# A change to a kernel

A Trainium2 kernel in raw Bass. Each change is traced through the code before it is run; then its result is given, and at the end why.

## The inputs

From the reference program:

~~~python
kernel_name = 'mk_sandwich_d1_jaxref_r8_a41854'
_drawn_inputs = setup_inputs
def setup_inputs(seed: int=0):
    np.random.seed(seed)
    _w = jnp.asarray
    def _L0_attn_setup():
        import jax, jax.numpy as jnp
        import numpy as np
        from jax import lax
        D_MODEL = 128
        STATE_DIM = 64
        BATCH = 4
        SEQ_LEN = 1024
        def _cayley_eigenvalues(a_params, n):
            half = n // 2
            a_full = jnp.zeros((n,), dtype=a_params.dtype)
            a_full = a_full.at[1:half + 1].set(a_params)
            a_full = a_full.at[half + 1:].set(-a_params[::-1][:n - half - 1])
            a_hat = jnp.fft.fft(a_full)
            omega = jnp.imag(a_hat)
            ones = jnp.ones_like(omega)
            num = lax.complex(ones, -omega)
            den = lax.complex(ones, omega)
            return num / den
        key = jax.random.key(seed)
        k1, k2, k3, k4 = jax.random.split(key, 4)
        u = jax.random.normal(k1, (BATCH, SEQ_LEN, D_MODEL), dtype=jnp.float32)
        a_params = jax.random.normal(k2, (STATE_DIM // 2,), dtype=jnp.float32) * 0.1
        B_w = jax.random.normal(k3, (STATE_DIM, D_MODEL), dtype=jnp.float32) / np.sqrt(D_MODEL)
        C_w = jax.random.normal(k4, (D_MODEL, STATE_DIM), dtype=jnp.float32) / np.sqrt(STATE_DIM)
        D = jnp.ones((D_MODEL,), dtype=jnp.float32)
        return {'u': u, 'a_params': a_params, 'B_w': B_w, 'C_w': C_w, 'D': D}
    _L0_attn_in = _L0_attn_setup()
    def _L0_ffn_setup():
        import jax, jax.numpy as jnp
        import numpy as np
        B, S, H = (2, 128, 128)
        E, F = (8, 512)
        GATE_TEMP = 0.1
        key = jax.random.key(seed)
        ks = jax.random.split(key, 6)
        s_h = 1.0 / np.sqrt(H)
        s_f = 1.0 / np.sqrt(F)
        return {'hidden_states': jax.random.normal(ks[0], (B, S, H), dtype=jnp.float32), 'w_router': jax.random.normal(ks[1], (H, E), dtype=jnp.float32) * s_h, 'w_gating': jax.random.normal(ks[2], (H, E), dtype=jnp.float32) * s_h, 'w_gate': jax.random.normal(ks[3], (E, H, F), dtype=jnp.float32) * s_h, 'w_up': jax.random.normal(ks[4], (E, H, F), dtype=jnp.float32) * s_h, 'w_down': jax.random.normal(ks[5], (E, F, H), dtype=jnp.float32) * s_f}
    _L0_ffn_in = _L0_ffn_setup()
    _d = {'L0_attn_u': _L0_attn_in['u'], 'L0_attn_a_params': _L0_attn_in['a_params'], 'L0_attn_B_w': _L0_attn_in['B_w'], 'L0_attn_C_w': _L0_attn_in['C_w'], 'L0_attn_D': _L0_attn_in['D'], 'L0_ffn_w_router': _L0_ffn_in['w_router'], 'L0_ffn_w_gating': _L0_ffn_in['w_gating'], 'L0_ffn_w_gate': _L0_ffn_in['w_gate'], 'L0_ffn_w_up': _L0_ffn_in['w_up'], 'L0_ffn_w_down': _L0_ffn_in['w_down']}
    _x0 = _d['L0_attn_u']
    _d['L0_attn_u'] = jax.random.normal(jax.random.fold_in(jax.random.key(seed), 1), (16, 512, 128), dtype=_x0.dtype)
    del _x0
    return _d
def setup_inputs(seed=0):
    import zlib
    import numpy as np
    out = dict(_drawn_inputs(seed))
    spreads = {'L0_attn_D': (1.0, 0.2)}
    factors = {}
    for name, (base, spread) in spreads.items():
        noise = np.random.default_rng([zlib.crc32(name.encode()), seed]).standard_normal(out[name].shape)
        drawn = base * np.exp(spread * noise) if base else spread * noise
        out[name] = jnp.asarray(drawn.astype(out[name].dtype))
    for name, factor in factors.items():
        out[name] = (out[name] * factor).astype(out[name].dtype)
    return out
~~~

## The kernel

This version passes the check below. Parts that the changes do not touch are left out, as marked.

~~~python
from contextlib import ExitStack
import numpy as np
import concourse.bass as bass
from concourse import mybir
P = 128
NCHUNK, SEQ, D = 16, 512, 128
NT = SEQ // P
NS = 64
E, F = 8, 512
NB = F // P
UNITS = E * NB
WCOLS = 3 * F
LAG = 4
RING = 5
GATE_SHARP = 10.0
PIECES = WCOLS // F
PE_PIECES = 9
STEP = 16
X_AT = {"load_x": 0, "stats_x": 4, "norm_x": 6, "scale_x_a": 9, "scale_x_b": 10, "block_x": 11, "hi_x": 16, "du": 17,
        "lo_x": 17, "bu": 19, "move_b": 19, "merge": 19, "enter_cos": 20, "enter_sin": 21, "scan": 22, "leave": 23,
        "move_sines": 24, "fold": 24, "hi_w": 25, "lo_w": 26, "c": 28, "y": 30, "block_y": 31}
Y_AT = {"stats_y": 6, "norm_y": 8, "z_a": 11, "z_b": 12, "residual": 12, "stats_x1": 14, "norm_x1": 15, "scale_x1_a": 18,
        "scale_x1_b": 19, "block_xe": 20, "hi_xe": 25, "lo_xe": 26, "logits": 28, "softmax": 29, "peak": 30, "silus": 31}
FIRST_X_AT = {"scale_x_a": 1, "scale_x_b": 2, "turn_x": 3, "hi_x": 4, "du": 4, "lo_x": 5, "bu": 7, "move_b": 7, "merge": 8, "enter_cos": 9, "enter_sin": 9, "scan": 10,
              "leave": 11, "move_sines": 12, "fold": 12, "hi_w": 13, "lo_w": 13, "c": 15, "y": 16}
FIRST_Y_AT = {"turn_y": 17, "stats_y": 17, "var_y": 18, "rstd_y": 18, "own_residual": 20, "stats_x1": 21, "var_x1": 22,
              "rstd_x1": 22, "shift_x1": 23, "scale_x1_a": 24, "scale_x1_b": 25, "turn_xe": 26, "hi_xe": 27, "lo_xe": 28,
              "logits": 29, "softmax": 30, "peak": 31}
SECOND_X_AT = {"stats_x": 5, "norm_x": 6, "scale_x_a": 11, "scale_x_b": 12, "block_x": 13, "hi_x": 18, "du": 19, "lo_x": 19,
               "bu": 22, "move_b": 22, "merge": 22, "enter_cos": 23, "enter_sin": 24, "scan": 25, "leave": 26, "move_sines": 27, "fold": 27, "hi_w": 28, "lo_w": 29, "c": 31}
LATE_Y_AT = {"y": 0, "block_y": 1}
OWN_AT = {"exps": 0, "products": 2, "weights": 3}
FIRST_OWN_AT = {"softmax": 1, "peak": 2, "silus": 3, "exps": 4, "products": 6, "weights": 7, "weigh": 11}
FIRST_HALF, SECOND_HALF = slice(0, SEQ // 2), slice(SEQ // 2, SEQ)
SECOND_OWN_AT = {"silus": 0, "exps": 1, "products": 2, "weights": 3}
FIN_AT = {"fin_turn": 7, "fin_stats": 13, "fin_norm": 18, "fin_a": 21, "fin_b": 22, "fin_add": 23}
def stages(b):
    if b == 0:
        return [(1, FIRST_X_AT), (1, FIRST_Y_AT), (2, SECOND_X_AT)]
    if b == 1:
        return [(2, LATE_Y_AT), (2, Y_AT), (3, X_AT)]
    return [(c, at) for c, at in ((b + 1, Y_AT), (b + 2, X_AT)) if c < NCHUNK]
LN_EPS = 1e-5
MIX_EPS = 1e-9
HALF = SEQ // 2
WARM = 5
LATE_SPLITS = (3, 4, 5, 8, 9, 11, 13, 14, 15, 17, 19, 21, 23, 26, 27)
SMALL = 32
PROJ = P + D + 2 * E
STORED = 16 * (D // SMALL)
X1S = 3
POOL_LO = (1, 3)
def on_pool(k):
    return k % 4 in POOL_LO
N_POOL_LO = sum(on_pool(k) for k in range(UNITS))
N_DVE_LO = UNITS - N_POOL_LO
def slot(c, k):
    return (UNITS * c + k) % RING
def lo_count(k):
    return sum(on_pool(j) == on_pool(k) for j in range(k + 1))
def build(nc, x_in, proj_in, angles_in, d_in, wgate_in, wup_in, wdown_in, out):
    f32, f32r = mybir.dt.float32, mybir.dt.float32r
    ALU, ACT, AX = mybir.AluOpType, mybir.ActivationFunctionType, mybir.AxisListType
    x_tok = x_in.rearrange("b (j p) d -> b p j d", p=P)
    out_tok = out.rearrange("b (j p) d -> b p j d", p=P)
    wdown_v = wdown_in.rearrange("e (b p) h -> e p b h", p=P)
    out_dram = nc.dram_tensor("out_scratch", [SEQ, D], f32, kind="Internal").ap()
    cw_dram = nc.dram_tensor("cw_scratch", [2, E, SEQ], f32, kind="Internal").ap()
    xn_dram = nc.dram_tensor("xn_scratch", [D, SEQ], f32, kind="Internal").ap()
    y_dram = nc.dram_tensor("y_scratch", [SEQ, D], f32, kind="Internal").ap()
    xe_dram = nc.dram_tensor("xe_scratch", [D, SEQ], f32, kind="Internal").ap()
    with ExitStack() as ctx:
        def sb(name, shape, dt=f32):
            return ctx.enter_context(nc.sbuf_tensor(name, shape, dt))
        def ps(name):
            return ctx.enter_context(nc.psum_tensor(name, [P, SEQ], f32))
        def sem(name):
            return ctx.enter_context(nc.semaphore(name))
        ident = sb("ident", [P, P])
        half = sb("half", [P, 2 * NT])
        pair_mean = sb("pair_mean", [P, 2 * NT, 2])
        stats13 = sb("stats13", [P, 2 * NT, 6])
        mv2 = sb("mv2", [P, NT, 2])
        minus = sb("minus", [P, P], f32r)
        angles = sb("angles", [NS // 2, P + 1])
        d_col = sb("d_col", [P, 1])
        w_hi, w_lo = sb("w_hi", [P, E, WCOLS], f32r), sb("w_lo", [P, E, WCOLS], f32r)
        stage = sb("stage", [P, 2, WCOLS])
        xe_hi, xe_lo = sb("xe_hi", [P, 2, SEQ], f32r), sb("xe_lo", [P, 2, SEQ], f32r)
        gate = sb("gate", [P, 2, SEQ])
        hid = sb("hid", [P, RING, SEQ])
        hid_hi, hid_lo = sb("hid_hi", [P, RING, SEQ], f32r), sb("hid_lo", [P, RING, SEQ], f32r)
        cw_b = sb("cw_b", [P, 4, SEQ])
        y_part = sb("y_part", [P, 2, SEQ])
        acc = sb("acc", [P, 2, SEQ])
        act_hi, act_lo = sb("act_hi", [P, SEQ], f32r), sb("act_lo", [P, SEQ], f32r)
        x_sb, xn = sb("x_sb", [P, 2, NT, D]), sb("xn", [P, NT, D])
        y_sb = sb("y_sb", [P, SEQ])
        v_sb, sum_sb = sb("v_sb", [P, SEQ]), sb("sum_sb", [P, SEQ])
# ... lines 100 to 136 left out
        cw_stored, cw_spread = sem("cw_stored"), [sem(f"cw_spread{i}") for i in range(4)]
# ... lines 138 to 141 left out
        parts_ready, sines_moved = sem("parts_ready"), sem("sines_moved")
# ... lines 143 to 145 left out
        bu_ready, w_ready, mixed_ready, y_ready = sem("bu_ready"), sem("w_ready"), sem("mixed_ready"), sem("y_ready")
# ... lines 147 to 149 left out
        logits_ready, raw_read, lg_ready, silus_ready = sem("logits_ready"), sem("raw_read"), sem("lg_ready"), sem("silus_ready")
        cw_ready, cw_t_ready, gate_scaled = sem("cw_ready"), sem("cw_t_ready"), sem("gate_scaled")
        x_stat, x_link, x_rstd, x1n_ready = sem("x_stat"), sem("x_link"), sem("x_rstd"), sem("x1n_ready")
        x_blocked, x_stored, xt_loaded = sem("x_blocked"), sem("x_stored"), sem("xt_loaded")
# ... lines 154 to 170 left out
        def lo_home(n):
            return (g_ps[0], u_ps[0], y_ps[0])[n % 3]
        diag = y_sb[:, 0:D]
        y_home = (n_ps, u_ps[1], m_ps, g_ps[1])
        SOFT_LINKS, ADDS = 8, E - 1
        LAST_LO_POOL, LAST_LO_DVE = UNITS - 2, UNITS - 1
        def for_chunks(body):
            for c in range(NCHUNK):
                body(c, c % 2, c == 0, c == NCHUNK - 1)
        block = ctx.enter_context(nc.Block())
        @block.sync
        def _(sp):
            def load_x(c):
                if c >= 2:
                    sp.wait_ge(x1_ready, c - 1)
                sp.dma_start(x_sb[:, c % 2], x_tok[c]).then_inc(x_loaded[c % 2], 16)
# ... lines 187 to 192 left out
            def load_expert(e):
                s = e % 2
                wait_staged(e, 0)
                sp.dma_start(stage[:, s, 0:F], wgate_in[e]).then_inc(w_loaded[s][0], 16)
                wait_staged(e, 1)
                sp.dma_start(stage[:, s, F:2 * F], wup_in[e]).then_inc(w_loaded[s][1], 16)
                wait_staged(e, 2)
                sp.dma_start(stage[:, s, 2 * F:].rearrange("p (b h) -> p b h", b=NB),
                             wdown_v[e]).then_inc(w_loaded[s][2], 16)
            def store_cw(c, par):
                sp.wait_ge(cw_t_ready, c + 1)
                sp.dma_start(cw_dram[par], cw_t[0:E, :]).then_inc(cw_stored, 16)
            def spread_cw(c, par, e, first):
# ... lines 206 to 211 left out
            def to_tokens(dram, src, done):
                blocks = dram.rearrange("(b c) (a r) -> a c b r", c=SMALL, r=SMALL)
                for a in range(D // SMALL):
                    sp.dma_start(blocks[a], src[a * SMALL:(a + 1) * SMALL, :].rearrange("c (b r) -> c b r", r=SMALL)
                                 ).then_inc(done, 16)
            def to_features(dram, src, done):
                blocks = dram.rearrange("(a r) (j b c) -> b r j a c", r=SMALL, j=NT, c=SMALL)
                for b in range(P // SMALL):
                    sp.dma_start(blocks[b], src[b * SMALL:(b + 1) * SMALL, :].rearrange("r (j a c) -> r j a c", j=NT, c=SMALL)
                                 ).then_inc(done, 16)
            def store_fin(c):
                sp.wait_ge(fin_turned, c + 1)
                if c > 0:
                    sp.wait_ge(fin_loaded, 16 * c)
                to_tokens(out_dram, acc_t, fin_stored)
            def load_fin(c):
                sp.wait_ge(fin_stored, STORED * (c + 1))
                if c > 0:
                    sp.wait_ge(fin_z, c)
                sp.dma_start(ffn[:], out_dram.rearrange("(j p) d -> p j d", p=P)).then_inc(fin_loaded, 16)
            def store_x_blocks(c):
                sp.wait_ge(x_blocked, c - 1)
                if c > 2:
                    sp.wait_ge(xt_loaded, 16 * (c - 2))
                to_features(xn_dram, mix_t, x_stored)
            def load_x_feat(c):
                sp.wait_ge(x_stored, STORED * (c - 1))
                if c > 2:
                    sp.wait_ge(act_lo_ready, 2 * c - 3)
                    sp.wait_ge(du_ready, c - 1)
                if c > 3:
                    sp.wait_ge(xe_lo_ready, c - 1)
                sp.dma_start(feat[:], xn_dram).then_inc(xt_loaded, 16)
            def store_y_blocks(c):
                sp.wait_ge(y_blocked, c - 1)
                if c > 2:
                    sp.wait_ge(y_loaded, 16 * (c - 2))
                to_tokens(y_dram, mix_t, y_stored)
            def load_y_tok(c):
                sp.wait_ge(y_stored, STORED * (c - 1))
                if c > 2:
                    sp.wait_ge(z_ready, c - 2)
                sp.dma_start(y_tok[:], y_dram.rearrange("(j p) d -> p j d", p=P)).then_inc(y_loaded, 16)
            def store_xe_blocks(c):
                sp.wait_ge(xe_blocked, c - 1)
                if c > 2:
                    sp.wait_ge(xet_loaded, 16 * (c - 2))
                to_features(xe_dram, acc_t, xe_stored)
            def load_xe_feat(c):
                sp.wait_ge(xe_stored, STORED * (c - 1))
                if c + 1 < NCHUNK:
                    sp.wait_ge(act_lo_ready, 2 * c + 1)
                    sp.wait_ge(du_ready, c + 1)
                sp.dma_start(feat[:], xe_dram).then_inc(xet_loaded, 16)
            def store_out(c):
                sp.wait_ge(fin_ready, c + 1)
                sp.dma_start(out_tok[c], o_sb[:]).then_inc(out_free, 16)
            sp.dma_start(angles[:], angles_in).then_inc(angle_loaded, 16)
            load_x(0)
            sp.dma_start(proj, proj_in).then_inc(small_loaded, 16)
            sp.dma_start(d_col[:], d_in).then_inc(small_loaded, 16)
            for e in range(2):
                load_expert(e)
            load_x(1)
            for e in range(2, 5):
                load_expert(e)
            def body(c, par, first, last):
                if c != 1 and c + 2 < NCHUNK:
                    load_x(c + 2)
                store_cw(c, par)
                for e in range(E):
                    spread_cw(c, par, e, first)
                    if e == 3 and not first:
                        store_fin(c - 1)
                        load_fin(c - 1)
                    if e == 3 and first:
                        load_expert(5)
                    if e == 4 and first:
                        load_expert(6)
                    if e == 4 and c + 2 < NCHUNK:
                        store_x_blocks(c + 2)
                        load_x_feat(c + 2)
                    if e == 5 and first:
                        load_expert(7)
                    if e == 7 and not first and not last:
                        store_xe_blocks(c + 1)
                        load_xe_feat(c + 1)
                if not first:
                    store_out(c - 1)
                if first:
                    load_x(3)
                if c + 2 < NCHUNK:
                    store_y_blocks(c + 2)
                    load_y_tok(c + 2)
            for_chunks(body)
            sp.wait_ge(end_pair, 1)
            sp.dma_start(out_tok[NCHUNK - 1][:, 0:NT // 2], o_sb[:, 0:NT // 2]).then_inc(out_free, 16)
            sp.wait_ge(fin_ready, NCHUNK)
            sp.dma_start(out_tok[NCHUNK - 1][:, NT // 2:], o_sb[:, NT // 2:]).then_inc(out_free, 16)
            sp.wait_ge(out_free, 16 * (NCHUNK + 2))
            sp.wait_ge(cw_stored, 16 * NCHUNK)
        @block.tensor
        def _(pe):
            def exact(dst, w_h, w_l, x_h, x_l, start=True, stop=True):
                nc.tensor.matmul(dst, w_h, x_h, start=start, stop=False)
                nc.tensor.matmul(dst, w_h, x_l, start=False, stop=False)
                return nc.tensor.matmul(dst, w_l, x_h, start=False, stop=stop)
            def turn(dst, src):
                for j in range(NT):
                    last = nc.tensor.transpose(dst[:, j * P:(j + 1) * P], src(j), ident[:])
                return last
            def make_lo(n):
                e, cols = n // PIECES, slice(n % PIECES * F, (n % PIECES + 1) * F)
                dst = lo_home(n)
                pe.wait_ge(w_hi_done, n + 1)
                if n >= 3:
                    pe.wait_ge(w_lo_act, n - 2)
                nc.tensor.matmul(dst[:], ident[:], stage[:, e % 2, cols], start=True, stop=False)
                nc.tensor.matmul(dst[:], minus[:], w_hi[:, e, cols], start=False, stop=True).then_inc(lo_made, 1)
            def early_turn_x(tiles):
                pe.wait_ge((x_pair, xn_ready)[tiles[0] // 2], 1)
                for j in tiles:
                    last = nc.tensor.transpose(n_ps[:, j * P:(j + 1) * P], xn[:, j, :], ident[:])
                return last
            def early_bu(cols):
                pe.wait_ge(x_copied, 1 if cols == FIRST_HALF else 2)
                return nc.tensor.matmul(m_ps[:, cols], proj[:, 0:P], hid[:, 0, cols], start=True, stop=True)
            def early_skip(tiles):
                for j in tiles:
                    nc.tensor.matmul(y_home[j][:, 0:P], hid[:, 0, j * P:(j + 1) * P], diag, start=True, stop=False)
            def early_c(tiles):
                for j in tiles:
                    last = nc.tensor.matmul(y_home[j][:, 0:P], v_sb[:, j * P:(j + 1) * P], proj[:, P:P + D],
                                            start=False, stop=True)
                    if j == 2:
                        last.then_inc(mixed_ready, 1)
                return last
            def early_turn_xe(dst, tiles):
                for i, j in enumerate(tiles):
                    last = nc.tensor.transpose(dst[:, i * P:(i + 1) * P], xn[:, j, :], ident[:])
                return last
            def keep_warm(n):
                for i in range(n):
                    last = nc.tensor.matmul(y_ps[1][:, 0:2 * P].rearrange("p (a b) -> p a b", a=2), ident[:],
                                            ident[:].unsqueeze(1).broadcast_to([P, 2, P]), start=True, stop=True)
                return last
            def mix_bu(c):
                pe.wait_ge(y_ready, c)
                if c == 1:
                    pe.wait_ge(xe_hi_ready, 1)
# ... lines 362 to 372 left out
            def first_turn_x():
                pe.wait_ge(xn_ready, 2)
                pe.wait_ge(raw_read, 1)
                turn(n_ps, lambda j: xn[:, j, :]).then_inc(xn_turned, 1)
            def first_turn_y():
                pe.wait_ge(y_ready, 2)
                turn(n_ps, lambda j: y_sb[:, j * P:(j + 1) * P]).then_inc(y_turned, 1)
            def first_turn_xe():
                pe.wait_ge(x1n_ready, 1)
                turn(n_ps, lambda j: xn[:, j, :]).then_inc(xe_turned, 1)
# ... lines 383 to 511 left out
            def body(c, par, first, last):
                for k in range(UNITS):
# ... lines 514 to 528 left out
                    for m, at in stages(c):
                        if k == at.get("bu"):
                            mix_bu(m)
                        if k == at.get("c"):
# ... lines 533 to 537 left out
                        if k == at.get("turn_xe"):
                            first_turn_xe()
                        if k == at.get("logits"):
                            mix_logits(m)
            for_chunks(body)
# ... lines 543 to 548 left out
        def _(act):
            def round_piece(e, i):
                act.wait_ge(w_loaded[e % 2][i], 16 * (e // 2 + 1))
                cols = slice(i * F, (i + 1) * F)
                nc.scalar.activation(w_hi[:, e, cols], stage[:, e % 2, cols], ACT.Copy).then_inc(w_hi_done, 1)
            def keep_lo(n):
                e, cols = n // PIECES, slice(n % PIECES * F, (n % PIECES + 1) * F)
                act.wait_ge(lo_made, n + 1)
                nc.scalar.activation(w_lo[:, e, cols], lo_home(n)[:], ACT.Copy).then_inc(w_lo_act, 1)
            def early_norm_x(tiles):
                for j in tiles:
                    last = nc.scalar.activation(xn[:, j, :], x_sb[:, 0, j, :], ACT.Identity, bias=shift[:, j:j + 1],
                                                scale=rstd[:, j:j + 1])
                last.then_inc((x_pair, xn_ready)[tiles[0] // 2], 1)
            def early_copy_x(cols):
                nc.scalar.activation(hid[:, 0, cols], n_ps[:, cols], ACT.Copy).then_inc(x_copied, 1)
            def early_diag():
                nc.scalar.activation(diag, ident[:], ACT.Copy, scale=d_col[:]).then_inc(diag_ready, 1)
            def early_hi_xe(h):
                act.wait_ge((xe_half_turned, xe_turned)[h], 1)
                nc.scalar.activation(xe_hi[:, 0, (FIRST_HALF, SECOND_HALF)[h]], (n_ps, m_ps)[h][:, 0:HALF],
                                     ACT.Copy).then_inc((xe_half_hi, xe_hi_ready)[h], 1)
# ... lines 571 to 599 left out
            def mix_move_b(c):
                act.wait_ge(bu_ready, c + 1)
                nc.scalar.activation(b_small, m_ps[NS:P, :], ACT.Copy).then_inc(b_moved, 1)
            def mix_move_sines(c):
                act.wait_ge(parts_ready, c)
                nc.scalar.activation(w_sin, m_ps[NS:P, :], ACT.Copy).then_inc(sines_moved, 1)
            def mix_hi_w(c):
                act.wait_ge(w_ready, c + 1)
                nc.scalar.activation(act_hi[0:NS, :], v_sb[0:NS, :], ACT.Copy).then_inc(act_hi_ready, 1)
            def mix_z(c, tiles):
                if tiles[0] == 0:
                    act.wait_ge(shift_ready, c)
                    if c >= X1S:
                        act.wait_ge(fin_ready, c - X1S + 1)
                for j in tiles:
                    last = nc.scalar.activation(x1[:, c % X1S, j, :], y_tok[:, j, :], ACT.Identity,
                                                bias=shift[:, j:j + 1], scale=rstd[:, j:j + 1])
                if tiles[-1] == NT - 1:
                    last.then_inc(z_ready, 1)
# ... lines 619 to 628 left out
            def mix_hi_xe(c):
# ... lines 630 to 634 left out
                nc.scalar.activation(xe_hi[:, c % 2, :], src[:], ACT.Copy).then_inc(xe_hi_ready, 1)
            def mix_silus(c):
                act.wait_ge(lg_ready, c + 1)
                nc.scalar.activation(e_neg[:], lg[:], ACT.Silu, bias=-1.0)
                nc.scalar.activation(e_pos[:], lg[:], ACT.Silu, bias=1.0, scale=-1.0).then_inc(silus_ready, 1)
# ... lines 640 to 648 left out
            def silu(c, k, first):
                act.wait_ge(g_done, UNITS * c + k + 1)
                if not (first and k < 2):
                    act.wait_ge(hid_ready, UNITS * c + k - 1)
                nc.scalar.activation(gate[:, k % 2, :], g_ps[k % 2][:], ACT.Silu).then_inc(gate_ready, 1)
            def hid_high(c, k, first):
                act.wait_ge(hid_ready, UNITS * c + k + 1)
                if not (first and k < RING):
                    act.wait_ge(down_done, UNITS * c + k + 1 - RING)
                nc.scalar.activation(hid_hi[:, slot(c, k), :], hid[:, slot(c, k), :], ACT.Copy).then_inc(hi_ready, 1)
            act.wait_ge(const_ready, 4)
            nc.scalar.activation(ang[:, 6:7], ident[:, 0:1], ACT.Silu)
            nc.scalar.activation(minus[:], ident[:], ACT.Copy, scale=-1.0).then_inc(minus_ready, 1)
            act.wait_ge(small_loaded, 32)
            nc.scalar.activation(proj[:, P + D + E:], proj[:, P + D + E:], ACT.Copy, scale=GATE_SHARP).then_inc(gate_scaled, 1)
            nc.scalar.activation(proj_hi[:, 0:NS], proj[:, 0:NS], ACT.Copy)
            nc.scalar.activation(proj_hi[:, P:], proj[:, P:P + D], ACT.Copy)
            nc.scalar.activation(proj_lo[:, NS:P], proj[:, 0:NS], ACT.Copy)
            act.wait_ge(gate_scaled, 1)
            nc.scalar.activation(router[:, 0, :], proj[:, P + D:], ACT.Copy).then_inc(proj_split, 1)
            round_piece(0, 0)
            act.wait_ge(x_shift, 1)
            early_norm_x((0, 1))
            early_norm_x((2, 3))
            keep_lo(0)
            act.wait_ge(xn_turned, 1)
            early_copy_x(FIRST_HALF)
            early_copy_x(SECOND_HALF)
            round_piece(0, 1)
            early_diag()
            round_piece(0, 2)
            keep_lo(1)
            round_piece(1, 0)
            round_piece(1, 1)
            keep_lo(2)
            keep_lo(3)
            round_piece(1, 2)
            round_piece(2, 0)
            keep_lo(4)
            keep_lo(5)
            round_piece(2, 1)
            keep_lo(6)
            round_piece(2, 2)
            early_hi_xe(0)
            keep_lo(7)
            keep_lo(8)
            def body(c, par, first, last):
                for k in range(UNITS):
                    if first and k == 1:
                        early_hi_xe(1)
                    silu(c, k, first)
                    if k >= 1:
                        hid_high(c, k - 1, first)
                    elif not first:
                        hid_high(c - 1, UNITS - 1, False)
                    if first and k in LATE_SPLITS:
                        n = PE_PIECES + LATE_SPLITS.index(k)
                        round_piece(n // PIECES, n % PIECES)
                    if first and k == FIRST_OWN_AT["silus"]:
                        mix_silus(0)
                    if c == 1 and k == SECOND_OWN_AT["silus"]:
                        mix_silus(1)
                    for m, at in stages(c):
                        if k == at.get("z_a"):
                            mix_z(m, (0, 1))
                        if k == at.get("z_b"):
                            mix_z(m, (2, 3))
                        if k == at.get("scale_x_a"):
                            mix_scale_x(m, (0, 1))
                        if k == at.get("scale_x_b"):
                            mix_scale_x(m, (2, 3))
                        if k == at.get("hi_x"):
                            mix_hi_x(m)
                        if k == at.get("du"):
                            mix_du(m)
                        if k == at.get("move_b"):
                            mix_move_b(m)
                        if k == at.get("move_sines"):
                            mix_move_sines(m)
                        if k == at.get("hi_w"):
                            mix_hi_w(m)
                        if k == at.get("scale_x1_a"):
                            mix_scale_x1(m, (0, 1))
                        if k == at.get("scale_x1_b"):
                            mix_scale_x1(m, (2, 3))
                        if k == at.get("hi_xe"):
                            mix_hi_xe(m)
                        if k == at.get("silus"):
                            mix_silus(m)
                    if not first:
                        if k == FIN_AT["fin_a"]:
                            fin_scale(c - 1, (0, 1))
                        if k == FIN_AT["fin_b"]:
                            fin_scale(c - 1, (2, 3))
            for_chunks(body)
            hid_high(NCHUNK - 1, UNITS - 1, False)
        @block.vector
        def _(dve):
            def measure(src, st, link):
                for j in range(NT):
                    last = nc.vector.bn_stats(st[:, j, :], src(j))
                last.then_inc(link, 1)
            def mean_var_1(st, m, ve, link, at):
                dve.wait_ge(link, at + 1)
                nc.vector.tensor_tensor(m[:], st[:, :, 1:3], st[:, :, 4:6], ALU.add)
                nc.vector.tensor_tensor(ve[:], st[:, :, 1], st[:, :, 4], ALU.subtract).then_inc(link, 1)
            def mean_var_2(m, ve, link, at):
                dve.wait_ge(link, at + 2)
                nc.vector.tensor_tensor(m[:], m[:], pair_mean[:, 0:m.shape[1]], ALU.mult)
                nc.vector.scalar_tensor_tensor(out=ve[:], in0=ve[:], scalar=0.25, in1=ve[:], op0=ALU.mult,
                                               op1=ALU.mult).then_inc(link, 1)
            def mean_var_3(m, ve, link, at):
                dve.wait_ge(link, at + 3)
                return nc.vector.scalar_tensor_tensor(out=ve[:], in0=m[:, :, 1], scalar=LN_EPS, in1=ve[:],
                                                      op0=ALU.add, op1=ALU.add)
            def mean_var(st, m, ve, link, at):
                mean_var_1(st, m, ve, link, at)
                mean_var_2(m, ve, link, at)
                return mean_var_3(m, ve, link, at)
            def shifts(dst, m, r):
                return nc.vector.scalar_tensor_tensor(out=dst, in0=m[:, :, 0], scalar=-1.0, in1=r[:],
                                                      op0=ALU.mult, op1=ALU.mult)
# ... lines 771 to 776 left out
            def early_moments(tiles):
                at = marks[0]
                mean_var(stats13[:, tiles], mv13[:, tiles], var_eps13[:, tiles], head_link, at - 1).then_inc(var_ready, 1)
                marks[0] += 2
            def first_var(n):
                mean_var(stats, mv, var_eps, first_link, 3 * (n - 1)).then_inc(var_ready, 1)
            def first_residual():
                dve.wait_ge(rstd_ready, 6)
                shifts(y_shift[:, 1], mv, rstd).then_inc(shift_ready, 1)
                for j in range(NT):
                    last = nc.vector.scalar_tensor_tensor(out=x1[:, 1, j, :], in0=n_ps[:, j * P:(j + 1) * P],
                                                          scalar=rstd[:, j:j + 1], in1=x_sb[:, 1, j, :],
                                                          op0=ALU.mult, op1=ALU.add)
                last.then_inc(x1_ready, 1)
            def scan_link(c, n):
                return 3 + 2 * (c - 1) + n
            def early_shift_x():
                dve.wait_ge(rstd_ready, 1)
                shifts(shift[:], mv, rstd).then_inc(x_shift, 1)
            def block_x(c):
                dve.wait_ge(xn_ready, c + 1)
                if c > 2:
                    dve.wait_ge(x_stored, STORED * (c - 2))
                if c > 2:
                    dve.wait_ge(y_stored, STORED * (c - 2))
                nc.vector.transpose(mix_t[:], xn[:].rearrange("p j d -> p (j d)")).then_inc(x_blocked, 1)
            def block_y(c):
                dve.wait_ge(y_ready, c + 1)
                dve.wait_ge(x_stored, STORED * (c - 1))
                nc.vector.transpose(mix_t[:], y_sb[:]).then_inc(y_blocked, 1)
            def block_xe(c):
                dve.wait_ge(x1n_ready, c)
                dve.wait_ge(fin_stored, STORED * (c - 1))
                if c > 2:
                    dve.wait_ge(xe_stored, STORED * (c - 2))
                nc.vector.transpose(acc_t[:], xn[:].rearrange("p j d -> p (j d)")).then_inc(xe_blocked, 1)
            def mix_lo_x(c):
                dve.wait_ge(act_hi_ready, 2 * c - 1)
                if c == 1:
                    dve.wait_ge(du_ready, 1)
                src = n_ps if c == 1 else feat
                nc.vector.tensor_tensor(act_lo[:], src[:], act_hi[:].bitcast(f32), ALU.subtract).then_inc(act_lo_ready, 1)
            def mix_merge(c):
                dve.wait_ge(b_moved, c)
                nc.vector.tensor_tensor(m_ps[0:NS, :], m_ps[0:NS, :], b_small, ALU.add).then_inc(bu_merged, 1)
            def mix_enter_cos(c):
                dve.wait_ge(bu_merged, c)
                if c == 1:
                    dve.wait_ge(cw_t_ready, 1)
                nc.vector.tensor_tensor(v_sb[0:NS, :], m_ps[0:NS, :], trig[0:NS, :], ALU.mult)
            def mix_enter_sin(c):
                nc.vector.tensor_tensor(v_sb[NS:P, :], m_ps[0:NS, :], trig[NS:P, :], ALU.mult).then_inc(mix_link, 1)
            def mix_scan(c):
                dve.wait_ge(mix_link, scan_link(c, 1))
                nc.vector.tensor_tensor_scan(sum_sb[:], v_sb[:], v_sb[:], 0.0, ALU.add, ALU.bypass).then_inc(mix_link, 1)
            def mix_leave(c):
                dve.wait_ge(mix_link, scan_link(c, 2))
                nc.vector.tensor_tensor(m_ps[:], sum_sb[:], trig[:], ALU.mult).then_inc(parts_ready, 1)
            def mix_fold(c):
                dve.wait_ge(sines_moved, c)
                nc.vector.tensor_tensor(v_sb[0:NS, :], m_ps[0:NS, :], w_sin, ALU.add).then_inc(w_ready, 1)
            def mix_lo_w(c):
                dve.wait_ge(w_ready, c + 1)
                dve.wait_ge(act_hi_ready, 2 * c)
                nc.vector.tensor_tensor(act_hi[NS:P, :], v_sb[0:NS, :], act_hi[0:NS, :].bitcast(f32),
                                        ALU.subtract).then_inc(act_lo_ready, 1)
            def mix_y(c):
                dve.wait_ge(mixed_ready, c + 1)
                nc.vector.tensor_tensor(y_sb[:], m_ps[:], y_sb[:], ALU.add).then_inc(y_ready, 1)
            def mix_stats_y(c):
                if c == 1:
                    dve.wait_ge(y_turned, 2)
                    measure(lambda j: n_ps[:, j * P:(j + 1) * P], stats, first_link)
                else:
                    dve.wait_ge(y_loaded, 16 * (c - 1))
                    measure(lambda j: y_tok[:, j, :], stats, stat_ready)
            def mix_stats_x1(c):
                dve.wait_ge(x1_ready, c + 1)
                measure(lambda j: x1[:, c % X1S, j, :], stats, first_link if c == 1 else stat_ready)
            def shift_x1(c):
                dve.wait_ge(rstd_ready, 5 + 2 * c)
                shifts(shift[:], mv, rstd).then_inc(x1_shift_ready, 1)
            def mix_lo_xe(c):
                dve.wait_ge(xe_hi_ready, c + 1)
                src = n_ps if c == 1 else feat
                nc.vector.tensor_tensor(xe_lo[:, c % 2, :], src[:], xe_hi[:, c % 2, :].bitcast(f32),
                                        ALU.subtract).then_inc(xe_lo_ready, 1)
            def groups(t):
                return t[:].rearrange("p j r e -> p (j r) e")
            def wide(t, n):
                return t.unsqueeze(2).broadcast_to([P, t.shape[1], n])
            def mix_softmax_in(c):
                dve.wait_ge(logits_ready, c + 1)
                for q in range(P // SMALL):
                    last = nc.vector.transpose(sum_sb[q * SMALL:(q + 1) * SMALL, 0:P], n_ps[0:SMALL, q * P:(q + 1) * P])
                last.then_inc(raw_read, 1)
                dve.wait_ge(raw_read, c + 1)
                parts = sum_sb[:, 0:P].rearrange("p (j h q) -> p j h q", h=2, q=2 * E)
                nc.vector.tensor_tensor(lg[:].rearrange("p j r e -> p j (r e)"), parts[:, :, 0, :], parts[:, :, 1, :],
                                        ALU.add).then_inc(soft_link, 1)
            def mix_peak(c):
                at, pair = SOFT_LINKS * c, "p j r -> p (j r)"
                dve.wait_ge(soft_link, at + 1)
                nc.vector.tensor_reduce(out=gmax[:].rearrange(pair), in_=groups(lg), op=ALU.max,
                                        axis=AX.X).then_inc(soft_link, 1)
                dve.wait_ge(soft_link, at + 2)
                nc.vector.tensor_tensor(groups(lg), groups(lg), wide(gmax[:].rearrange(pair), E),
                                        ALU.subtract).then_inc(lg_ready, 1)
            def mix_exps(c):
                at = SOFT_LINKS * c + 2
                dve.wait_ge(silus_ready, c + 1)
                nc.vector.reciprocal(e_pos[:], e_pos[:]).then_inc(soft_link, 1)
                dve.wait_ge(soft_link, at + 1)
                nc.vector.scalar_tensor_tensor(out=groups(lg), in0=groups(e_neg), scalar=-1.0, in1=groups(e_pos),
                                               op0=ALU.mult, op1=ALU.mult).then_inc(soft_link, 1)
            def mix_products(c):
                at = SOFT_LINKS * c + 4
                dve.wait_ge(soft_link, at)
                nc.vector.tensor_tensor(pr[:], lg[:, :, 0, :], lg[:, :, 1, :], ALU.mult)
# ... lines 896 to 900 left out
            def mix_weights(c):
# ... lines 902 to 915 left out
                for q in range(P // SMALL):
                    last = nc.vector.transpose(cw_t[:, q * P:(q + 1) * P], v_sb[q * SMALL:(q + 1) * SMALL, 0:P])
                last.then_inc(cw_t_ready, 1)
            def fin_turn(c, par):
                dve.wait_ge(part_added, ADDS * (c + 1))
# ... lines 921 to 926 left out
            def fin_stats(c):
                dve.wait_ge(fin_loaded, 16 * (c + 1))
                measure(lambda j: ffn[:, j, :], stats2, fin_stat)
# ... lines 930 to 936 left out
            def fin_mean_var_last():
                mean_var(stats2, mv2, var_eps2, fin_link, 0).then_inc(fin_var, 1)
# ... lines 939 to 965 left out
            def mark(ins):
                marks[0] += 1
                ins.then_inc(head_link, 1)
                return marks[0]
# ... lines 970 to 1002 left out
            def square_norm():
                then(nc.vector.tensor_tensor(norm, low[:, 2, 2:3], low[:, 2, 2:3], ALU.mult))
                links[0] += 1
                nc.vector.scalar_tensor_tensor(out=norm, in0=low[:, 1, 2:3], scalar=low[:, 1, 2:3], in1=norm,
                                               op0=ALU.mult, op1=ALU.add).then_inc(trig_link, 1)
            def to_unit(n):
                dve.wait_ge(trig_link, links[0])
                then(nc.vector.tensor_scalar(norm, norm, -1.0, 2.0, ALU.mult, ALU.add))
                then(nc.vector.tensor_scalar(low[:, :, n:n + 1], low[:, :, n:n + 1], norm, None, ALU.mult))
# ... lines 1012 to 1050 left out
            def square(t):
                return t.rearrange("p (a b) -> p a b", b=STEP)
            def coarse_by(t, h):
                return t[:, h, 0:STEP].unsqueeze(2).broadcast_to([P, STEP, STEP])
            def fine_by(h):
                return low[:, h, 0:STEP].unsqueeze(1).broadcast_to([P, STEP, STEP])
            def products(t):
                nc.vector.tensor_tensor(square(part_a), coarse_by(t, 0), fine_by(1), ALU.mult)
                return nc.vector.tensor_tensor(square(part_b), coarse_by(t, 1), fine_by(2), ALU.mult)
# ... lines 1060 to 1065 left out
            def enter(cols):
                return nc.vector.tensor_tensor(v_sb[:, cols], m_ps[:, cols], trig[:, cols], ALU.mult)
            def run_sum(cols, begin):
                return nc.vector.tensor_tensor_scan(mix_t[:, cols], v_sb[:, cols], v_sb[:, cols], begin, ALU.add, ALU.bypass)
            def leave(cols):
                return nc.vector.tensor_tensor(v_sb[:, cols], mix_t[:, cols], trig[:, cols], ALU.mult)
            def add_z(j):
                return nc.vector.scalar_tensor_tensor(out=x1[:, 0, j, :], in0=y_home[j][:, 0:P],
                                                      scalar=rstd[:, j:j + 1], in1=x_sb[:, 0, j, :], op0=ALU.mult, op1=ALU.add)
            def keep_shift(tiles):
                return nc.vector.scalar_tensor_tensor(out=y_shift[:, 0, tiles], in0=mv[:, tiles, 0], scalar=-1.0,
                                                      in1=rstd[:, tiles], op0=ALU.mult, op1=ALU.mult)
            def scale_x1(j):
                return nc.vector.tensor_scalar(xn[:, j, :], x1[:, 0, j, :], mv[:, j, 0:1], rstd[:, j:j + 1], ALU.subtract,
                                               ALU.mult)
            def lo_xe(src, cols):
                return nc.vector.tensor_tensor(xe_lo[:, 0, cols], src[:, 0:HALF], xe_hi[:, 0, cols].bitcast(f32),
                                               ALU.subtract)
# ... lines 1084 to 1097 left out
            dve.wait_ge(head_link, summed)
            leave(FIRST_HALF).then_inc(w_half, 1)
            dve.wait_ge(trig_link, links[0])
            then(products(steps_a))
            nc.vector.tensor_tensor(trig[:, SECOND_HALF], part_a, part_b, ALU.add).then_inc(trig_ready, 1)
            dve.wait_ge(trig_ready, 1)
            enter(SECOND_HALF).then_inc(bu_read, 1)
            dve.wait_ge(y_half_made, 1)
            nc.vector.bn_stats(stats[:, 0, :], y_home[0][:, 0:P])
            mark(nc.vector.bn_stats(stats[:, 1, :], y_home[1][:, 0:P]))
            early_moments(slice(0, 2))
            dve.wait_ge(bu_read, 1)
            summed = mark(run_sum(SECOND_HALF, mix_t[:, HALF - 1:HALF]))
            dve.wait_ge(head_link, summed)
            leave(SECOND_HALF).then_inc(w_ready, 1)
            dve.wait_ge(rstd_ready, 2)
            early_one = mark(add_z(0))
            early_two = mark(add_z(1))
            keep_shift(slice(0, 2))
            dve.wait_ge(head_link, early_one)
            nc.vector.bn_stats(stats[:, 0, :], x1[:, 0, 0, :])
            dve.wait_ge(head_link, early_two)
            nc.vector.bn_stats(stats[:, 1, :], x1[:, 0, 1, :])
            dve.wait_ge(y_turned, 1)
            nc.vector.bn_stats(stats[:, 2, :], y_home[2][:, 0:P])
            mark(nc.vector.bn_stats(stats[:, 3, :], y_home[3][:, 0:P]))
            early_moments(slice(0, 4))
            mix_stats_x(1)
            marks[0] += 1
            dve.wait_ge(rstd_ready, 3)
            scale_x1(0)
            scale_x1(1).then_inc(xn_half, 1)
            late_one = mark(add_z(2))
            add_z(3).then_inc(x1_ready, 1)
            dve.wait_ge(head_link, late_one)
            nc.vector.bn_stats(stats[:, 2, :], x1[:, 0, 2, :])
            keep_shift(slice(2, 4)).then_inc(y_ready, 1)
            dve.wait_ge(x1_ready, 1)
            mark(nc.vector.bn_stats(stats[:, 3, :], x1[:, 0, 3, :]))
            early_moments(slice(2, 8))
            dve.wait_ge(xe_half_hi, 1)
            lo_xe(n_ps, FIRST_HALF).then_inc(xe_half_lo, 1)
            dve.wait_ge(rstd_ready, 4)
            scale_x1(2)
            scale_x1(3).then_inc(xn_half, 1)
            def body(c, par, first, last):
                for k in range(UNITS):
                    if first and k == 1:
                        dve.wait_ge(xe_hi_ready, 1)
                        lo_xe(m_ps, SECOND_HALF).then_inc(xe_lo_ready, 1)
                    hidden(c, k, first)
                    if k >= 1:
                        hid_low(c, k - 1, first)
                    elif not first:
                        hid_low(c - 1, UNITS - 1, False)
                    if first and k == 0:
                        dve.wait_ge(rstd_ready, 5)
                        shifts(shift3[:], mv3, rstd3).then_inc(x_shift, 1)
                    if first and k == 2:
                        dve.wait_ge(proj_split, 2)
                        nc.vector.memset(proj_lo[:, 0:NS].bitcast(f32), 0.0)
                        nc.vector.memset(proj_lo[NS:P, P:P + D].bitcast(f32), 0.0)
                    own = FIRST_OWN_AT if first else SECOND_OWN_AT if c == 1 else OWN_AT
                    if k == own.get("softmax"):
                        mix_softmax_in(0)
                    if k == own.get("peak"):
                        mix_peak(0)
                    if k == own["exps"]:
                        mix_exps(c)
                    if k == own["products"]:
                        mix_products(c)
                    if k == own["weights"]:
                        mix_weights(c)
                    if first and k == FIRST_OWN_AT["weigh"]:
                        weigh(0, 0, 0, True)
                    if k % NB == 0 and k >= (12 if first else 8):
                        weigh(c, par, k // NB - 2, first)
                    if k in (0, 4) and not first:
                        weigh(c - 1, 1 - par, E - 2 + k // NB, False)
                    for m, at in stages(c):
                        if k == at.get("own_residual"):
                            first_residual()
                        if k == at.get("stats_y"):
                            mix_stats_y(m)
                        if k == at.get("stats_x"):
                            mix_stats_x(m)
                        if k == at.get("block_x"):
                            block_x(m)
                        if k == at.get("stats_x1"):
                            mix_stats_x1(m)
                        if k == at.get("var_y"):
                            first_var(1)
                        if k == at.get("var_x1"):
                            first_var(2)
                        if k == at.get("shift_x1"):
                            shift_x1(1)
                        if k == at.get("block_xe"):
                            block_xe(m)
                        if k == at.get("lo_xe"):
                            mix_lo_xe(m)
                        if k == at.get("lo_x"):
                            mix_lo_x(m)
                        if k == at.get("merge"):
                            mix_merge(m)
                        if k == at.get("enter_cos"):
                            mix_enter_cos(m)
                        if k == at.get("enter_sin"):
                            mix_enter_sin(m)
                        if k == at.get("scan"):
                            mix_scan(m)
                        if k == at.get("leave"):
                            mix_leave(m)
                        if k == at.get("fold"):
                            mix_fold(m)
                        if k == at.get("lo_w"):
                            mix_lo_w(m)
                        if k == at.get("softmax"):
                            mix_softmax_in(m)
                        if k == at.get("peak"):
                            mix_peak(m)
                        if k == at.get("y"):
                            mix_y(m)
                        if k == at.get("block_y"):
                            block_y(m)
                    if not first:
                        if k == FIN_AT["fin_turn"]:
# ... lines 1224 to 1261 left out
        def _(pool):
            def split_piece(e, i):
                pool.wait_ge(w_hi_done, PIECES * e + i + 1)
                cols = slice(i * F, (i + 1) * F)
                nc.gpsimd.tensor_tensor(w_lo[:, e, cols], stage[:, e % 2, cols], w_hi[:, e, cols].bitcast(f32),
                                        ALU.subtract).then_inc(w_lo_done, 1)
            def early_rstd(n, tiles=slice(0, NT)):
                pool.wait_ge(var_ready, n)
                nc.gpsimd.tensor_tensor(rstd13[:, tiles], var_eps13[:, tiles], half[:, tiles], ALU.pow).then_inc(rstd_ready, 1)
# ... lines 1271 to 1294 left out
            def mix_residual(c):
                pool.wait_ge(z_ready, c - 1)
                nc.gpsimd.tensor_tensor(x1[:, c % X1S], x_sb[:, c % 2], x1[:, c % X1S], ALU.add).then_inc(x1_ready, 1)
# ... lines 1298 to 1308 left out
            def fin_rsqrt_last():
                pool.wait_ge(fin_var, 1)
                nc.gpsimd.tensor_tensor(rstd2[:], var_eps2[:], half[:, 0:NT], ALU.pow).then_inc(fin_rstd, 1)
            def fin_residual(c, par):
                pool.wait_ge(fin_z, c + 1)
                nc.gpsimd.tensor_tensor(o_sb[:], x1[:, c % X1S], o_sb[:], ALU.add).then_inc(fin_ready, 1)
# ... lines 1315 to 1340 left out
            def body(c, par, first, last):
                for k in range(UNITS):
# ... lines 1343 to 1353 left out
                    for m, at in stages(c):
                        if k == at.get("norm_y"):
                            mix_norm(m, 1)
                        if k == at.get("rstd_y"):
                            early_rstd(5)
                        if k == at.get("rstd_x1"):
                            early_rstd(6)
                        if k == at.get("residual"):
                            mix_residual(m)
                        if k == at.get("norm_x"):
                            mix_norm_x(m)
                        if k == at.get("norm_x1"):
                            mix_norm(m, 2)
                    if not first:
# ... lines 1368 to 1389 left out
def kernel(L0_attn_u, L0_attn_a_params, L0_attn_B_w, L0_attn_C_w, L0_attn_D, L0_ffn_w_router, L0_ffn_w_gating,
# ... lines 1391 to 1405 left out
    args = [nc.dram_tensor(n, a.shape, mybir.dt.from_np(a.dtype), kind="ExternalInput").ap() for n, a in arrays.items()]
    args.append(nc.dram_tensor("x_out", (NCHUNK, SEQ, D), mybir.dt.float32, kind="ExternalOutput").ap())
# ... lines 1408 to 1410 left out
~~~

## The check

Each version is built for the chip and then run in the instruction-level simulator with its race detector on. The run must end, and the outputs must be finite and agree with the reference within bounds. A version can fail by a data race, a semaphore race, a deadlock, NaN or inf, wrong values, a read of memory that it has not written, or a refusal by the build. The simulator fills memory that was never written with NaN and refuses most reads of bytes that still belong to an earlier tile.

## Change 1, to the kernel above

~~~diff
--- before.py
+++ after.py
@@ -27,8 +27,11 @@
               "rstd_x1": 22, "shift_x1": 23, "scale_x1_a": 24, "scale_x1_b": 25, "turn_xe": 26, "hi_xe": 27, "lo_xe": 28,
               "logits": 29, "softmax": 30, "peak": 31}
 SECOND_X_AT = {"stats_x": 5, "norm_x": 6, "scale_x_a": 11, "scale_x_b": 12, "block_x": 13, "hi_x": 18, "du": 19, "lo_x": 19,
-               "bu": 22, "move_b": 22, "merge": 22, "enter_cos": 23, "enter_sin": 24, "scan": 25, "leave": 26, "move_sines": 27, "fold": 27, "hi_w": 28, "lo_w": 29, "c": 31}
-LATE_Y_AT = {"y": 0, "block_y": 1}
+               "bu": 22, "move_b": 22, "merge": 22, "enter_cos": 31}
+LATE_X_AT = {"enter_sin": 0, "scan": 1, "leave": 2, "move_sines": 3, "fold": 3, "hi_w": 4, "lo_w": 5, "c": 7, "y": 8,
+             "block_y": 9}
+LATE_Y_AT = {"stats_y": 13, "norm_y": 14, "z_a": 17, "z_b": 18, "residual": 18, "stats_x1": 19, "norm_x1": 20, "scale_x1_a": 22,
+             "scale_x1_b": 23, "block_xe": 24, "hi_xe": 28, "lo_xe": 29, "logits": 29, "softmax": 30, "peak": 31}
 OWN_AT = {"exps": 0, "products": 2, "weights": 3}
 FIRST_OWN_AT = {"softmax": 1, "peak": 2, "silus": 3, "exps": 4, "products": 6, "weights": 7, "weigh": 11}
 FIRST_HALF, SECOND_HALF = slice(0, SEQ // 2), slice(SEQ // 2, SEQ)
@@ -38,7 +41,7 @@
     if b == 0:
         return [(1, FIRST_X_AT), (1, FIRST_Y_AT), (2, SECOND_X_AT)]
     if b == 1:
-        return [(2, LATE_Y_AT), (2, Y_AT), (3, X_AT)]
+        return [(2, LATE_X_AT), (2, LATE_Y_AT), (3, X_AT)]
     return [(c, at) for c, at in ((b + 1, Y_AT), (b + 2, X_AT)) if c < NCHUNK]
 LN_EPS = 1e-5
 MIX_EPS = 1e-9
@@ -706,7 +709,7 @@
                         round_piece(n // PIECES, n % PIECES)
                     if first and k == FIRST_OWN_AT["silus"]:
                         mix_silus(0)
-                    if c == 1 and k == SECOND_OWN_AT["silus"]:
+                    if c in (1, 2) and k == SECOND_OWN_AT["silus"]:
                         mix_silus(1)
                     for m, at in stages(c):
                         if k == at.get("z_a"):
@@ -1157,7 +1160,7 @@
                         dve.wait_ge(proj_split, 2)
                         nc.vector.memset(proj_lo[:, 0:NS].bitcast(f32), 0.0)
                         nc.vector.memset(proj_lo[NS:P, P:P + D].bitcast(f32), 0.0)
-                    own = FIRST_OWN_AT if first else SECOND_OWN_AT if c == 1 else OWN_AT
+                    own = FIRST_OWN_AT if first else SECOND_OWN_AT if c in (1, 2) else OWN_AT
                     if k == own.get("softmax"):
                         mix_softmax_in(0)
                     if k == own.get("peak"):
~~~

### Trace

1. Hunks in the diff's order.
- `SECOND_X_AT` (chunk 2, body 0) loses everything after `merge` at 22. `enter_cos` moves from 23 to 31. It touches `v_sb`, `m_ps`, `mix_link`.
- New `LATE_X_AT` (chunk 2, body 1): `enter_sin` 0, `scan` 1, `leave` 2, `move_sines`/`fold` 3, `hi_w` 4, `lo_w` 5, `c` 7, `y` 8, `block_y` 9. It touches `v_sb`, `sum_sb`, `m_ps`, `act_hi`, `y_sb`, `mix_t`, and semaphores `parts_ready`, `w_ready`, `y_ready`, `y_blocked`.
- `LATE_Y_AT` now holds chunk 2's y side: `stats_y` 13 to `peak` 31, with no `silus`.
- `stages(1)` returns `LATE_X_AT`, `LATE_Y_AT`, and `X_AT` for chunk 3.
- ACT: `mix_silus(1)` is issued at k = 0 of bodies 1 and 2 (`lg`, `e_neg`, `e_pos`, `silus_ready`).
- DVE: `own` is `SECOND_OWN_AT` for bodies 1 and 2 (exps 1, products 2, weights 3).

2. Chunk 2's rotation on DVE. At body 0, k = 31, `mix_enter_cos(2)` waits `bu_merged` >= 2, which `merge` at k = 22 supplies. At body 1, k = 0, `mix_enter_sin(2)` increments `mix_link`. `scan_link(2, 1)` = 3 + 2 + 1 = 6 and `scan_link(2, 2)` = 7. Moving the calls does not change the number of increments, so those counts stay as they were. `mix_leave(2)` gives `parts_ready` 2, which `mix_move_sines(2)` waits for. `mix_fold(2)` waits `sines_moved` >= 2. In ACT's program at k = 3, `move_sines` precedes `hi_w` at 4. No crossing appears here.

3. Does `v_sb` collide with `mix_weights(1)` at body 1, k = 3? The visible end of that function reads `v_sb[q * SMALL:(q + 1) * SMALL, 0:P]`; its middle lines are left out. `mix_scan(2)` at k = 1 has read `v_sb`, and `mix_leave(2)` at k = 2 waits for that scan's `mix_link` increment. `mix_fold(2)` writes `v_sb[0:NS]` after the transposes on the same Vector queue. The Trainium skill says the Vector queue is strict FIFO and the next operation starts once the pipeline is empty; it warns only of read-after-write. The fold is write-after-read. What `w_sin` and `b_small` are views of is left out.

4. Order of the shared statistics. In body 1 the calls are `stats_x(3)` at 4, `norm_x(3)` at 6, `stats_y(2)` at 13, `norm_y(2)` at 14, `stats_x1(2)` at 19, `norm_x1(2)` at 20. The old order was also x, y, x1. The `shift` users run `z` 17/18, `scale_x1` 22/23, again in the old order. `act_hi` goes `hi_w(2)` at 4 and `hi_x(3)` at 16. The order holds; part of the norm code is left out.

5. `mix_t` and SP. `block_y(2)` now runs at body 1, k = 9 (formerly k = 1), with `y_ready` needed from `mix_y(2)` at k = 8. Who waits for it? SP, at the end of its body 0 (c + 2 = 2): `store_y_blocks(2)` does `sp.wait_ge(y_blocked, c - 1)`, i.e. >= 1. Then `load_y_tok(2)` waits `y_stored` >= STORED * 1. The first `block_y` anywhere is `block_y(2)`, since chunk 1 takes the turned path. SP therefore cannot leave body 0 before DVE passes k = 9 of body 1.

6. What does SP owe DVE before k = 9? SP's body 1 begins with `store_cw(1, 1)`, which waits `cw_t_ready` >= 2 (given at DVE k = 3), then `spread_cw(1, 1, 0, False)`. That is the load filling `cw_b` with chunk 1's weights for expert 0, and it sits behind `store_y_blocks(2)` in SP's program.

7. DVE at body 1, k = 8: `if k % NB == 0 and k >= (12 if first else 8): weigh(c, par, k // NB - 2, first)` gives `weigh(1, 1, 0, False)`. It stands above the `for m, at in stages(c)` loop, so it precedes `mix_y(2)` at k = 8 and `block_y(2)` at k = 9. The body of `weigh` is left out. The semaphores `cw_spread` are four, matching `cw_b`'s four slots, and only SP's `spread_cw` is placed to deliver chunk 1's expert-0 weights; the consumer has to wait for them to have the values at all.

8. Can anything free the pair? SP waits `y_blocked` >= 1 ← DVE `block_y(2)` at k = 9 ← DVE `weigh(1, 1, 0)` at k = 8 ← `spread_cw(1, 1, 0)` ← SP. Body 0's spreads all belong to chunk 0, and the kernel's loads of chunk 1's weights appear nowhere before SP's body 1. The old `"block_y": 1` ran well before k = 8. In bodies c >= 2, `block_y(c + 1)` is taken from the earlier body at 31, before the next body's `weigh` at 8. Only the new placement closes a cycle: a hang in body 1.

9. ACT's body 2, k = 0. `mix_silus(1)` waits `act.wait_ge(lg_ready, c + 1)` = 2, already met by chunk 1. Chunk 2's `lg` is written by `mix_peak(2)` at DVE body 1, k = 31, whose increment is the third. Is it ordered otherwise? `silu(2, 0)` needs `hid_ready` >= 63 and `hid_high(1, 31)` needs 64. `hidden(1, 31)` is issued before `mix_peak(2)` in the same k. The visible waits do not cover the subtraction on `lg`, so ACT's read can overlap it. This is a second fault, a data race, but it lies a whole body after the hang.

10. Remaining: `mix_exps(2)` at body 2, k = 1 waits `silus_ready` >= 3, and the third call of `mix_silus` supplies it, so that count agrees. `block_x(3)` at k = 11 waits `y_stored` >= STORED, after `block_y(2)` at k = 9, consistent apart from step 8.

11. Weighing. The cycle of step 8 holds on every schedule, given that `weigh` waits for its weights, and stops all engines. The race on `lg` in step 9 needs body 2, which is not reached. An earlier clash through an unseen alias of `w_sin` remains a minor possibility. The forecast is a deadlock between SP's `y_blocked` wait and DVE's `weigh(1, 1, 0)`.

Verdict before the run: it deadlocks (chance of passing: 3 in 100).

### Result

The version failed with a data race.

~~~text
RaceCondition: Single-core race (core 0)
WRITE(v_sb) without proper synchronization with prior op READ(v_sb) which is DVE instruction #258, but this WRITE is only synchronized with DVE instructions through #257.
Prior Instruction I-12453 : DVE StreamTranspose wait:S[cw_stored]>=16 out=[dt.float32@acc_t_set:[[512, 32], [1, 128]]] in=[dt.float32@v_sb_set:[[512, 32], [1, 128]]] 
Current Instruction I-12458 : DVE TensorTensor wait:S[sines_moved]>=2 out=[dt.float32@v_sb_set:[[512, 64], [1, 512]]] in=[dt.float32@m_ps_set:[[512, 64], [1, 512]], dt.float32@sum_sb_set:[[512, 64], [1, 512]]] op=AluOpType.add  update:S[w_ready]++1
~~~

## Trying a fix

The current instruction is `mix_fold(2)`: it adds `m_ps` and `sum_sb`, waits `sines_moved` >= 2 and writes `v_sb`. The prior one, DVE #258, is a transpose of `mix_weights(1)` reading 32 rows and 128 columns of `v_sb`. Both stand at body 1, k = 3, weights first; the fold is ordered only through #257. Entry `"fold": 3` put it there. Queue order, which step 3 trusted, does not count. The fold needs the transposes' completion, `cw_t_ready` >= 2, and no later step of body 1 has to move.

Two faults lie behind it. Step 8's cycle: `block_y` must precede `weigh` at k = 8, so `y` and `block_y` go to 7, in front of `fin_turn` too. Step 9's race: `mix_silus(1)` in body 2 must wait for `lg_ready` 3, hence `mix_silus(c)`.

~~~diff
--- before.py
+++ after.py
@@ -29,6 +29,6 @@
 SECOND_X_AT = {"stats_x": 5, "norm_x": 6, "scale_x_a": 11, "scale_x_b": 12, "block_x": 13, "hi_x": 18, "du": 19, "lo_x": 19,
                "bu": 22, "move_b": 22, "merge": 22, "enter_cos": 31}
-LATE_X_AT = {"enter_sin": 0, "scan": 1, "leave": 2, "move_sines": 3, "fold": 3, "hi_w": 4, "lo_w": 5, "c": 7, "y": 8,
-             "block_y": 9}
+LATE_X_AT = {"enter_sin": 0, "scan": 1, "leave": 2, "move_sines": 3, "fold": 3, "hi_w": 4, "lo_w": 5, "c": 7, "y": 7,
+             "block_y": 7}
 LATE_Y_AT = {"stats_y": 13, "norm_y": 14, "z_a": 17, "z_b": 18, "residual": 18, "stats_x1": 19, "norm_x1": 20, "scale_x1_a": 22,
              "scale_x1_b": 23, "block_xe": 24, "hi_xe": 28, "lo_xe": 29, "logits": 29, "softmax": 30, "peak": 31}
@@ -711,5 +711,5 @@
                         mix_silus(0)
                     if c in (1, 2) and k == SECOND_OWN_AT["silus"]:
-                        mix_silus(1)
+                        mix_silus(c)
                     for m, at in stages(c):
                         if k == at.get("z_a"):
@@ -838,4 +838,6 @@
             def mix_fold(c):
                 dve.wait_ge(sines_moved, c)
+                if c == 2:
+                    dve.wait_ge(cw_t_ready, 2)
                 nc.vector.tensor_tensor(v_sb[0:NS, :], m_ps[0:NS, :], w_sin, ALU.add).then_inc(w_ready, 1)
             def mix_lo_w(c):
~~~

The second `cw_t_ready` increment comes from the last transpose of `mix_weights(1)`, issued before the fold, so the new wait is satisfiable and orders both the reads and earlier writes of `v_sb`. With `block_y` at 7, SP can leave body 0 before `weigh(1, 1, 0)` needs its spread. `mix_silus(2)` now waits for chunk 2's peak. The remaining risk is a left-out wait or alias met by the shifted y side; a pass is more likely than not. Chance of passing: 66 in 100.

The patched version passed the check.

The run confirms the patched version under the check, not on a chip. The `cw_t_ready` wait removes the reported race. By the skill's model of held Vector instructions the fold would wait on a chip anyway, so for that race the wait only satisfies the check. `y` and `block_y` come one and two steps earlier. That step 8's cycle was real rests on the left-out body of `weigh`, so it is likely only. The `block_y` and `mix_silus(c)` hunks were not tested alone and are not proven necessary.

## Why change 1 failed

The rule comes from the message: same-queue order does not satisfy the checker for a Vector write after a Vector read. Before the change `mix_fold(2)` ran in body 0 at k = 27, before the transposes of `mix_weights(1)` were issued, so the fold needed no wait for them.

On a chip only the checker objects, by the Trainium skill's VectorE model. The last transpose reads from quadrant 3, while the fold's 64-row SBUF input cannot start there. The fold is therefore held until every earlier Vector instruction has finished. That is not run.

The trace in hindsight. Step 3 found the exact pair and closed it wrongly on "strict FIFO", assuming queue order suffices for a write after a read. It also left out the skill's remark that a next op which is not held starts earlier. The printed code had the sign: `mix_enter_cos` guards the `v_sb` write against the earlier weights transposes with `if c == 1: dve.wait_ge(cw_t_ready, 1)`. `mix_fold` had no such wait. Step 1 is also wrong to list `mix_link` for `enter_cos`: `mix_enter_cos` neither waits for it nor increments it. Nothing rested on that.

Steps 5 to 8 describe a likely hang, not run, later than k = 3. The ranking in step 11 was wrong because step 3 had been closed. The patched version has `"block_y": 7`, ahead of the first `weigh` of chunk 1, so it does not have that cycle.

Step 9's `lg` race, also not run, is absent there too: `mix_silus(c)` waits for `lg_ready` >= 3 in body 2.

To carry over. When a rescheduled Vector write lands behind a Vector read of the same bytes, look for a semaphore wait, on the write or on an instruction between the two, that covers that read, and compare it with guards such as `cw_t_ready` on the buffer's other writers. For such a pair, Vector queue order alone does not satisfy this checker.
